# Graph layer: layer norm, masked attention, convolution, gated sum, residual

A Trainium2 kernel in raw Bass, and a series of changes to it. Each change is traced through the code, then its result is given.

The kernel normalises 16 tiles of 128 rows into `x_sb`, splits the result into fp16 high and low halves (`nat_hi`, `nat_lo`), and turns tiles 0 to 9 on the tensor engine and tiles 10 to 15 by DMA transpose into `h0t_hi` and `h0t_lo`, which are views of slots 16 to 23 of `e_hi` and `e_lo`. `wide` multiplies the turned tiles by the weights for the attention values and scores, while `b_pair` and `b_products` form the convolution side from the adjacency blocks in `adj16`. A main loop of 32 steps builds the masked scores in a `z` ring of three, takes their exponentials on the scalar engine and stores them as halves in 12 double slots for `a_pair`. The output stage joins both sides with tanh-based gates and adds the input, read again into `x_sb`. Each engine runs its own program in order, and hand-written semaphore counts order the engines and DMAs against one another.

## The inputs

The reference program's inputs, by name, type and shape:

~~~text
x: float32 [2048, 256]
adj: float32 [2048, 2048]
L0_gnn_W_sa: float32 [256, 256]
L0_gnn_a_sa: float32 [1, 512]
L0_gnn_W_gcnb: float32 [256, 256]
L0_gnn_b_gcnb: float32 [256]
L0_gnn_Wa: float32 [1, 512]
L0_gnn_ba: float32 [1]
L0_gnn_Wb: float32 [1, 512]
L0_gnn_bb: float32 [1]
~~~

## The kernel

This version passes the check below.

~~~python
from contextlib import ExitStack
import math
import concourse.bass as bass
from concourse import mybir
F32 = mybir.dt.float32
F16 = mybir.dt.float16
ALU = mybir.AluOpType
ACT = mybir.ActivationFunctionType
P = 128
N = 2048
D = 256
NT = N // P
KT = D // P
GT = 4
NG = NT // GT
CW = 512
NC = N // CW
NPAIR = NT // 2
JP = NT // 2
NE = NC * JP
ZRING = 3
LAG = 2
ESLOT = 12
ADJ = 3
AGG = 3
BANK = 512
H_SCALE = 2.0 ** 8
W_SCALE = 2.0 ** 5
PROD = H_SCALE * W_SCALE
MV_SCALE = 2.0 ** 4
E_SCALE = 2.0 ** 15
FAR = 60000.0
LN_EPS = 1e-5
SUM_EPS = 1e-5
SLOPE = 0.01
CA, CB, SL, SR = range(4)
NX = 4
WA = D + NX
WG = D + 2
C_AVEC, C_WT = 0, 4
C_END = C_WT + KT * D
R_BAB, R_BIAS = 0, 2
R_END = R_BIAS + D
WARM = 7
UNITS = ((0, 1), (1, 2), (2, 4), (4, 6), (6, 8), (8, 10), (10, 12), (12, 14), (14, 16))
NU = len(UNITS)
SL_PARTS = ((0, 8), (8, 16))
SL_UNIT = 5
SL_BANKS = (6, 0)
SL_COLS = slice(BANK - P, BANK)
X_PARTS = ((0, 1), (1, 2), (2, 4), (4, 6), (6, 8), (8, 12), (12, 16))
LATE = 3
ONTIME = NPAIR - LATE
NTURN = NU - LATE
WIDE_BANKS = (6, 2, 6, 2, 6, 2, 0, 2)
B_BANKS = (4, 6, 4, 4)
ADJ_PIECES = ((0, 0, 2), (0, 2, 4), (0, 4, 8), (0, 8, 12), (0, 12, 16), (1, 0, 8), (1, 8, 16), (2, 0, 8), (2, 8, 16), (3, 0, 8), (3, 8, 16))
def x_part(u):
    return next(i for i, (lo, hi) in enumerate(X_PARTS) if lo <= UNITS[u][0] < hi)
def piece_of(c, j):
    return next(i for i, (pc, lo, hi) in enumerate(ADJ_PIECES) if pc == c and lo <= j < hi)
def build(nc, x, adj_t, w_wide, w_post, consts, rows, sl_line, out):
    with ExitStack() as ctx:
        def sb(name, shape, dt):
            return ctx.enter_context(nc.sbuf_tensor(name, shape, dt))
        def sem(name):
            return ctx.enter_context(nc.semaphore(name))
        ps = ctx.enter_context(nc.psum_tensor("ps", [P, 8, BANK], F32))
        wa_sb = sb("wa_sb", [P, KT, WG], F32)
        wg_sb = sb("wg_sb", [P, KT, WG], F32)
        c_sb = sb("c_sb", [P, C_END], F32)
        r_sb = sb("r_sb", [P, R_END], F32)
        wa_hi = sb("wa_hi", [P, KT, WA], F16)
        wa_lo = sb("wa_lo", [P, KT, WA], F16)
        wg_hi = sb("wg_hi", [P, KT, WG], F16)
        wg_lo = sb("wg_lo", [P, KT, WG], F16)
        ident = sb("ident", [P, P], F32)
        table = sb("table", [P, 1], F32)
        log_e = sb("log_e", [P, 1], F32)
        log_s = sb("log_s", [P, 1], F32)
        power = sb("power", [P, 2], F32)
        x_sb = sb("x_sb", [P, NT, D], F32)
        stats = sb("stats", [P, NT, 6], F32)
        mean_var = sb("mean_var", [P, NT, 2], F32)
        var_s = sb("var_s", [P, NT], F32)
        neg_mean = sb("neg_mean", [P, NT], F32)
        rstd = sb("rstd", [P, NT], F32)
        shift = sb("shift", [P, NT], F32)
        nat_hi = sb("nat_hi", [P, NT, D], F16)
        nat_lo = sb("nat_lo", [P, NT, D], F16)
        mv_hi = sb("mv_hi", [P, NT, D + 2], F16)
        mv_lo = sb("mv_lo", [P, NT, D + 2], F16)
        exs = sb("exs", [P, NT, NX], F32)
        factor_l = sb("factor_l", [P, NT], F32)
        scale_a = sb("scale_a", [P, NT], F32)
        column = sb("column", [P, NT], F32)
        eps_col = sb("eps_col", [P, NT], F32)
        gate_c = sb("gate_c", [P, NT, 2], F32)
        sl_row = sb("sl_row", [P, N], F32)
        adj16 = sb("adj16", [P, ADJ, NT, CW], F16)
        e_hi = sb("e_hi", [P, 2 * ESLOT, CW], F16)
        e_lo = sb("e_lo", [P, 2 * ESLOT, CW], F16)
        h0t_hi = e_hi[:, 16:24, :].rearrange("p s (a k n) -> p (s a) k n", k=KT, n=P)
        h0t_lo = e_lo[:, 16:24, :].rearrange("p s (a k n) -> p (s a) k n", k=KT, n=P)
        zeros = e_hi[:, 0, :]
        z = sb("z", [P, ZRING, 2, CW], F32)
        far = sb("far", [P, 2, 2, CW], F16)
        agg_hi = sb("agg_hi", [P, AGG, KT, CW], F16)
        agg_lo = sb("agg_lo", [P, AGG, KT, CW], F16)
        gate_in = sb("gate_in", [P, 2, 2, 2], F32)
        gate_t = sb("gate_t", [P, 2, 2, 2], F32)
        gate_b = sb("gate_b", [P, 2, 2], F32)
        den = sb("den", [P, 2, 2], F32)
        rden = sb("rden", [P, 2, 2], F32)
        weight_a = sb("weight_a", [P, 2, 2], F32)
        part_b = sb("part_b", [P, 2, D], F32)
        sl_turn = [c_sb[0:hi - lo, C_WT + h * P:C_WT + (h + 1) * P] for h, (lo, hi) in enumerate(SL_PARTS)]
        gated_b = sb("gated_b", [P, 2, 2, D], F32)
        logit = sb("logit", [P, 2, 2, D], F32)
        res = sb("res", [P, 2, 2, D], F32)
        x_landed = [sem(f"x_landed{i}") for i in range(len(X_PARTS))]
        x_back = [sem(f"x_back{g}") for g in range(NG)]
        wa_landed = sem("wa_landed")
        wg_landed = sem("wg_landed")
        rows_landed = sem("rows_landed")
        adj_landed = [sem(f"adj_landed{i}") for i in range(len(ADJ_PIECES))]
        res_free = [sem(f"res_free{s}") for s in range(2)]
        ident_ready = sem("ident_ready")
        consts_ready = sem("consts_ready")
        c_landed = sem("c_landed")
        wl_product = sem("wl_product")
        zeros_ready = sem("zeros_ready")
        wa_high = sem("wa_high")
        wl_high = sem("wl_high")
        wa_low = sem("wa_low")
        wa_ready = sem("wa_ready")
        wg_high = sem("wg_high")
        wg_ready = sem("wg_ready")
        stats_done = sem("stats_done")
        moments_done = sem("moments_done")
        var_ready = sem("var_ready")
        rstd_ready = sem("rstd_ready")
        norm_ready = sem("norm_ready")
        h0_done = sem("h0_done")
        nat_high = sem("nat_high")
        nat_ready = sem("nat_ready")
        turned = sem("turned")
        h0t_high = sem("h0t_high")
        h0t_ready = sem("h0t_ready")
        h0t_landed = [sem(f"h0t_landed{p}") for p in range(ONTIME, NPAIR)]
        wide_product = sem("wide_product")
        exs_ready = sem("exs_ready")
        factors_done = sem("factors_done")
        scales_ready = sem("scales_ready")
        mv_high = sem("mv_high")
        mv_ready = sem("mv_ready")
        column_done = sem("column_done")
        column_high = sem("column_high")
        narrow_ready = sem("narrow_ready")
        sl_turned = sem("sl_turned")
        sl_moved = sem("sl_moved")
        sl_stored = [sem(f"sl_stored{h}") for h in range(2)]
        sl_ready = [sem(f"sl_ready{h}") for h in range(2)]
        xh_ready = sem("xh_ready")
        b_done = sem("b_done")
        agg_high = sem("agg_high")
        agg_ready = sem("agg_ready")
        far_ready = sem("far_ready")
        z_done = sem("z_done")
        exp_done = sem("exp_done")
        e_high = sem("e_high")
        e_ready = sem("e_ready")
        e_used = sem("e_used")
        post_product = sem("post_product")
        gate_arg = sem("gate_arg")
        b_read = sem("b_read")
        gate_tanh = sem("gate_tanh")
        gate_b_done = sem("gate_b_done")
        b_gated = sem("b_gated")
        a_done = sem("a_done")
        den_done = sem("den_done")
        rden_done = sem("rden_done")
        weight_done = sem("weight_done")
        a_read = sem("a_read")
        tanh_done = sem("tanh_done")
        res_ready = sem("res_ready")
        wt_sb = c_sb[:, C_WT:C_END].rearrange("p (k d) -> p k d", k=KT)
        wl_bank = ps[:, 7, 0:2 * KT].rearrange("p (k n) -> p k n", k=KT)
        last_halves = (slice(D // 2, D), slice(0, D // 2))
        last_banks = (3, 1)
        def turn_bank(u):
            n = (UNITS[u][1] - UNITS[u][0]) * P
            return ps[:, u % 2, 0:KT * n].rearrange("p (t k n) -> p t k n", k=KT, n=P)
        def h0t_tiles(tile, u):
            return tile[:, UNITS[u][0]:UNITS[u][1], :, :]
        def wide_bank(t):
            return WIDE_BANKS[t // 2] + t % 2
        block = ctx.enter_context(nc.Block())
        @block.sync
        def _(sp):
            def load_x(i):
                lo, hi = X_PARTS[i]
                sp.dma_start(x_sb[:, lo:hi, :], x[:, lo:hi, :]).then_inc(x_landed[i], 16)
            load_x(0)
            load_x(1)
            load_x(2)
            sp.dma_start(wa_sb[:, :, :], w_wide).then_inc(wa_landed, 16)
            sp.dma_start(c_sb[:, :], consts).then_inc(c_landed, 16)
            load_x(3)
            sp.wait_ge(x_landed[2], 16)
            load_x(4)
            sp.wait_ge(x_landed[3], 16)
            load_x(5)
            sp.wait_ge(x_landed[4], 16)
            load_x(6)
            sp.wait_ge(x_landed[6], 16)
            sp.dma_start(wg_sb[:, :, :], w_post).then_inc(wg_landed, 16)
            sp.dma_start(r_sb[:, :], rows).then_inc(rows_landed, 16)
            def sl_store(h):
                lo, hi = SL_PARTS[h]
                sp.wait_ge(sl_moved, h + 1)
                sp.dma_start(sl_line[lo * P:hi * P].rearrange("(t i) -> t i", i=P), sl_turn[h]).then_inc(sl_stored[h], 16)
            def sl_spread(h):
                sp.wait_ge(sl_stored[h], 16)
                part = slice(SL_PARTS[h][0] * P, SL_PARTS[h][1] * P)
                sp.dma_start(sl_row[:, part], sl_line[part].partition_broadcast(P)).then_inc(sl_ready[h], 16)
            def turn_by_dma(p):
                ts = slice(2 * p, 2 * p + 2)
                for have, nat, h0t in ((nat_high, nat_hi, h0t_hi), (nat_ready, nat_lo, h0t_lo)):
                    sp.wait_ge(have, p + 1)
                    sp.dma_start(h0t[:, ts, :, :].rearrange("p t k n -> p (t k) n"),
                                 nat[:, ts, :].rearrange("p t d -> p (t d)"),
                                 transpose=True).then_inc(h0t_landed[p - ONTIME], 16)
            sp.wait_ge(adj_landed[piece_of(0, NT - 1)], 16)
            turn_by_dma(ONTIME)
            sl_store(0)
            turn_by_dma(ONTIME + 1)
            sl_spread(0)
            for p in range(ONTIME + 2, NPAIR):
                turn_by_dma(p)
            for p in range(ONTIME, NPAIR):
                sp.wait_ge(h0t_landed[p - ONTIME], 32)
            sp.wait_ge(turned, NTURN)
            sp.wait_ge(nat_ready, NPAIR)
            for g in range(NG):
                ts = slice(g * GT, (g + 1) * GT)
                sp.dma_start(x_sb[:, ts, :], x[:, ts, :]).then_inc(x_back[g], 16)
            sl_store(1)
            sl_spread(1)
            for p in range(NPAIR - 1):
                sp.wait_ge(res_ready, p + 1)
                sp.dma_start(out[:, 2 * p:2 * p + 2, :], res[:, p % 2, :, :]).then_inc(res_free[p % 2], 16)
            sp.wait_ge(res_ready, NPAIR)
            sp.dma_start(out[:, NT - 2, :], res[:, 1, 0, :]).then_inc(res_free[1], 16)
            for k, cols in enumerate(last_halves):
                sp.wait_ge(res_ready, NPAIR + 1 + k)
                sp.dma_start(out[:, NT - 1, cols], res[:, 1, 1, cols]).then_inc(res_free[1], 16)
            sp.wait_ge(res_free[0], 16 * (NPAIR // 2))
            sp.wait_ge(res_free[1], 16 * (NPAIR // 2 + 2))
        @block.gpsimd
        def _(pool):
            def load_adj(i):
                c, lo, hi = ADJ_PIECES[i]
                pool.dma_start(adj16[:, c % ADJ, lo:hi, :], adj_t[c, :, lo:hi, :]).then_inc(adj_landed[i], 16)
            def norms(u):
                ts = slice(*UNITS[u])
                pool.wait_ge(var_ready, u + 1)
                pool.tensor_tensor(rstd[:, ts], var_s[:, ts], power[:, 0:UNITS[u][1] - UNITS[u][0]], ALU.pow).then_inc(rstd_ready, 1)
                pool.wait_ge(rstd_ready, u + 1)
                pool.tensor_tensor(shift[:, ts], neg_mean[:, ts], rstd[:, ts], ALU.mult).then_inc(norm_ready, 1)
            pool.memset(power[:, :], -0.5).then_inc(ident_ready, 1)
            pool.memset(ident[:, :], 0.0).then_inc(ident_ready, 1)
            pool.wait_ge(ident_ready, 2)
            pool.affine_select(out=ident[:, :], in_=ident[:, :], compare_op=ALU.not_equal, fill=1.0,
                               base=0, pattern=[[-1, P]], channel_multiplier=1).then_inc(ident_ready, 1)
            pool.wait_ge(x_landed[0], 16)
            load_adj(0)
            norms(0)
            norms(1)
            load_adj(1)
            norms(2)
            load_adj(2)
            norms(3)
            load_adj(3)
            norms(4)
            load_adj(4)
            norms(5)
            load_adj(5)
            norms(6)
            norms(7)
            norms(8)
            for p in range(ONTIME, NPAIR):
                pool.wait_ge(h0t_landed[p - ONTIME], 32)
            load_adj(6)
            load_adj(7)
            load_adj(8)
            pool.wait_ge(scales_ready, NPAIR)
            pool.tensor_scalar(column[:, :], scale_a[:, :], PROD, None, ALU.mult).then_inc(column_done, 1)
            pool.wait_ge(column_done, 1)
            pool.tensor_copy(mv_hi[:, :, D], column[:, :]).then_inc(column_high, 1)
            pool.wait_ge(column_high, 1)
            pool.tensor_tensor(mv_lo[:, :, D], column[:, :], mv_hi[:, :, D], ALU.subtract).then_inc(narrow_ready, 1)
            pool.wait_ge(factors_done, 1)
            pool.tensor_scalar(eps_col[:, :], factor_l[:, :], SUM_EPS * E_SCALE * MV_SCALE, None, ALU.mult)
            pool.wait_ge(rows_landed, 16)
            for m in range(2):
                ins = pool.tensor_scalar(gate_c[:, :, m], exs[:, :, CA + m], r_sb[:, R_BAB + m:R_BAB + m + 1], None, ALU.add)
            ins.then_inc(narrow_ready, 1)
            pool.wait_ge(b_done, 1)
            pool.wait_ge(far_ready, JP)
            load_adj(9)
            load_adj(10)
        @block.scalar
        def _(act):
            def h0_tiles(u):
                act.wait_ge(norm_ready, u + 1)
                for t in range(*UNITS[u]):
                    act.activation(x_sb[:, t, :], x_sb[:, t, :], ACT.Relu, bias=shift[:, t:t + 1],
                                   scale=rstd[:, t:t + 1]).then_inc(h0_done, 1)
            def h0t_highs(u):
                act.wait_ge(turned, u + 1)
                act.activation(h0t_tiles(h0t_hi, u), turn_bank(u), ACT.Copy).then_inc(h0t_high, 1)
            def nat_highs(p):
                ts = slice(2 * p, 2 * p + 2)
                act.wait_ge(h0_done, 2 * p + 2)
                act.activation(nat_hi[:, ts, :], x_sb[:, ts, :], ACT.Copy).then_inc(nat_high, 1)
            def mv_highs(p):
                act.wait_ge(exs_ready, p + 1)
                if p == SL_UNIT - 1:
                    sl_lines(0)
                act.activation(scale_a[:, 2 * p:2 * p + 2], exs[:, 2 * p:2 * p + 2, SR], ACT.Exp, bias=log_s[:, 0:1],
                               scale=-SLOPE).then_inc(scales_ready, 1)
                act.wait_ge(scales_ready, p + 1)
                for t in range(2 * p, 2 * p + 2):
                    act.activation(mv_hi[:, t, 0:D], ps[:, wide_bank(t), 0:D], ACT.Copy,
                                   scale=scale_a[:, t:t + 1]).then_inc(mv_high, 1)
            def sl_lines(h):
                act.wait_ge(sl_turned, h + 1)
                act.activation(sl_turn[h], ps[0:SL_PARTS[h][1] - SL_PARTS[h][0], SL_BANKS[h], SL_COLS], ACT.Copy).then_inc(sl_moved, 1)
            def agg_highs(c):
                act.wait_ge(b_done, c + 1)
                if c >= AGG:
                    act.wait_ge(post_product, 2 * (c - AGG) + 2)
                bank = B_BANKS[c]
                act.activation(agg_hi[:, c % AGG, :, :], ps[:, bank:bank + 2, :], ACT.Copy, scale=1.0 / H_SCALE)\
                    .then_inc(agg_high, 1)
            def act_exp(n):
                act.wait_ge(z_done, n + 1)
                act.activation(z[:, n % ZRING, :, :], z[:, n % ZRING, :, :], ACT.Exp, bias=log_e[:, 0:1],
                               scale=SLOPE - 1.0).then_inc(exp_done, 1)
            def act_high(n):
                if n >= ESLOT:
                    act.wait_ge(e_used, n - ESLOT + 1)
                elif n == 8:
                    act.wait_ge(wide_product, NT)
                act.wait_ge(exp_done, n + 1)
                s = 2 * (n % ESLOT)
                act.activation(e_hi[:, s:s + 2, :], z[:, n % ZRING, :, :], ACT.Copy).then_inc(e_high, 1)
            def half_added(g):
                xs = x_sb[:, g * GT:(g + 1) * GT, :]
                act.wait_ge(x_back[g], 16)
                act.activation(xs, xs, ACT.Copy, bias=0.5).then_inc(xh_ready, 1)
            def gates(p):
                act.wait_ge(gate_arg, p + 1)
                if p >= 2:
                    act.wait_ge(weight_done, p - 1)
                act.activation(gate_t[:, p % 2, :, :], gate_in[:, p % 2, :, :], ACT.Tanh, scale=0.5).then_inc(gate_tanh, 1)
            def gated(p):
                act.wait_ge(b_read, p + 1)
                act.wait_ge(gate_b_done, p + 1)
                if p >= 2:
                    act.wait_ge(a_read, p - 1)
                for q in range(2):
                    ins = act.activation(gated_b[:, p % 2, q, :], part_b[:, q, :], ACT.Copy, scale=gate_b[:, p % 2, q:q + 1])
                ins.then_inc(b_gated, 1)
            def squashed(p, n, q=slice(0, 2), cols=slice(0, D)):
                act.wait_ge(a_read, n + 1)
                act.activation(logit[:, p % 2, q, cols], logit[:, p % 2, q, cols], ACT.Tanh, scale=0.25).then_inc(tanh_done, 1)
            act.wait_ge(consts_ready, 1)
            act.activation(table[:, :], log_e[:, :], ACT.Exp)
            h0_tiles(0)
            h0_tiles(1)
            h0t_highs(0)
            h0t_highs(1)
            h0_tiles(2)
            nat_highs(0)
            nat_highs(1)
            h0t_highs(2)
            mv_highs(0)
            h0_tiles(3)
            nat_highs(2)
            for p in range(1, NPAIR):
                if p + 2 < NTURN:
                    h0t_highs(p + 2)
                if p + 2 < NPAIR:
                    h0_tiles(p + 3)
                    nat_highs(p + 2)
                if p < ONTIME:
                    mv_highs(p)
            agg_highs(0)
            act.wait_ge(wg_landed, 16)
            act.activation(wg_hi[:, :, :], wg_sb[:, :, :], ACT.Copy, scale=W_SCALE).then_inc(wg_high, 1)
            for n in range(NE):
                act_exp(n)
                if n >= 1:
                    act_high(n - 1)
                if n == 2:
                    mv_highs(5)
                if n == 3:
                    mv_highs(6)
                if n == 5:
                    mv_highs(7)
                    act.activation(factor_l[:, :], exs[:, :, SL], ACT.Exp, scale=SLOPE).then_inc(factors_done, 1)
                if n in (4, 7, 8, 9):
                    half_added((4, 7, 8, 9).index(n))
                if n == 6:
                    agg_highs(1)
                    sl_lines(1)
                if n == 10:
                    agg_highs(2)
                    gates(0)
                if n == 11:
                    gated(0)
                if n == 13:
                    gates(1)
                if n == 14:
                    gated(1)
                    squashed(0, 0)
                if n == 16:
                    squashed(1, 1)
                if n == 19:
                    agg_highs(3)
                for p in range(2, 6):
                    if n == 4 * p + 10:
                        gates(p)
                    if n == 4 * p + 11:
                        gated(p)
                    if n == 4 * p + 14 and n < NE:
                        squashed(p, p)
            act_high(NE - 1)
            for p in range(2, 6):
                if 4 * p + 10 >= NE:
                    gates(p)
                if 4 * p + 11 >= NE:
                    gated(p)
                if 4 * p + 14 >= NE:
                    squashed(p, p)
            gates(6)
            gated(6)
            squashed(6, 6)
            gates(7)
            gated(7)
            squashed(7, 7, slice(0, 1))
            for k, cols in enumerate(last_halves):
                squashed(7, 8 + k, slice(1, 2), cols)
        @block.vector
        def _(dve):
            dve.memset(zeros, 0.0).then_inc(zeros_ready, 1)
            dve.memset(log_e[:, :], math.log(E_SCALE))
            dve.memset(log_s[:, :], math.log(MV_SCALE / PROD)).then_inc(consts_ready, 1)
            def moments(u):
                lo, hi = UNITS[u]
                dve.wait_ge(x_landed[x_part(u)], 16)
                for t in range(lo, hi):
                    dve.bn_stats(stats[:, t, :], x_sb[:, t, :]).then_inc(stats_done, 1)
                for t in range(lo, hi):
                    dve.wait_ge(stats_done, t + 1)
                    dve.bn_aggr(mean_var[:, t, :], stats[:, t, :]).then_inc(moments_done, 1)
                dve.wait_ge(moments_done, hi)
                dve.tensor_scalar(neg_mean[:, lo:hi], mean_var[:, lo:hi, 0], -1.0, None, ALU.mult)
                dve.tensor_scalar(var_s[:, lo:hi], mean_var[:, lo:hi, 1], LN_EPS, H_SCALE ** -2, ALU.add, ALU.mult)\
                    .then_inc(var_ready, 1)
            def w_wide():
                dve.wait_ge(wa_landed, 16)
                dve.tensor_scalar(wa_hi[:, :, 0:WG], wa_sb[:, :, :], W_SCALE, None, ALU.mult).then_inc(wa_high, 1)
                dve.wait_ge(wa_high, 1)
                dve.scalar_tensor_tensor(out=wa_lo[:, :, 0:WG], in0=wa_sb[:, :, :], scalar=W_SCALE, in1=wa_hi[:, :, 0:WG],
                                         op0=ALU.mult, op1=ALU.subtract).then_inc(wa_low, 1)
            def w_scores():
                dve.wait_ge(wl_product, 1)
                dve.tensor_scalar(wa_hi[:, :, WG:WA], wl_bank, W_SCALE, None, ALU.mult).then_inc(wl_high, 1)
                dve.wait_ge(wl_high, 1)
                dve.scalar_tensor_tensor(out=wa_lo[:, :, WG:WA], in0=wl_bank, scalar=W_SCALE, in1=wa_hi[:, :, WG:WA],
                                         op0=ALU.mult, op1=ALU.subtract).then_inc(wa_ready, 1)
            def w_post_low():
                dve.wait_ge(wg_high, 1)
                dve.scalar_tensor_tensor(out=wg_lo[:, :, :], in0=wg_sb[:, :, :], scalar=W_SCALE, in1=wg_hi[:, :, :],
                                         op0=ALU.mult, op1=ALU.subtract).then_inc(wg_ready, 1)
            def h0t_lows(u):
                dve.wait_ge(h0t_high, u + 1)
                dve.tensor_tensor(h0t_tiles(h0t_lo, u), turn_bank(u), h0t_tiles(h0t_hi, u), ALU.subtract).then_inc(h0t_ready, 1)
            def nat_lows(p):
                ts = slice(2 * p, 2 * p + 2)
                dve.wait_ge(nat_high, p + 1)
                dve.tensor_tensor(nat_lo[:, ts, :], x_sb[:, ts, :], nat_hi[:, ts, :], ALU.subtract).then_inc(nat_ready, 1)
            def narrow_results(p):
                bank = wide_bank(2 * p)
                dve.wait_ge(wide_product, 2 * p + 2)
                dve.tensor_scalar(exs[:, 2 * p:2 * p + 2, :], ps[:, bank:bank + 2, D:D + NX], 1.0 / PROD, None, ALU.mult)\
                    .then_inc(exs_ready, 1)
            def mv_lows(p):
                for t in range(2 * p, 2 * p + 2):
                    dve.wait_ge(mv_high, t + 1)
                    dve.scalar_tensor_tensor(out=mv_lo[:, t, 0:D], in0=ps[:, wide_bank(t), 0:D],
                                             scalar=scale_a[:, t:t + 1], in1=mv_hi[:, t, 0:D],
                                             op0=ALU.mult, op1=ALU.subtract).then_inc(mv_ready, 1)
            def agg_lows(c):
                dve.wait_ge(agg_high, c + 1)
                bank = B_BANKS[c]
                dve.scalar_tensor_tensor(out=agg_lo[:, c % AGG, :, :], in0=ps[:, bank:bank + 2, :], scalar=1.0 / H_SCALE,
                                         in1=agg_hi[:, c % AGG, :, :], op0=ALU.mult, op1=ALU.subtract).then_inc(agg_ready, 1)
            def dve_far(n):
                c, j = n // JP, 2 * (n % JP)
                dve.wait_ge(adj_landed[piece_of(c, j)], 16)
                if n >= 2:
                    dve.wait_ge(z_done, n - 1)
                dve.tensor_scalar(far[:, n % 2, :, :], adj16[:, c % ADJ, j:j + 2, :], -FAR, FAR, ALU.mult, ALU.add)\
                    .then_inc(far_ready, 1)
            def dve_z(n):
                c, j = n // JP, 2 * (n % JP)
                if j == 0:
                    dve.wait_ge(sl_ready[c // 2], 16)
                if n >= ZRING:
                    dve.wait_ge(e_ready, n - ZRING + 1)
                dve.wait_ge(far_ready, n + 1)
                for u in range(2):
                    ins = dve.scalar_tensor_tensor(out=z[:, n % ZRING, u, :], in0=sl_row[:, c * CW:(c + 1) * CW],
                                                   scalar=exs[:, j + u, SR:SR + 1], in1=far[:, n % 2, u, :],
                                                   op0=ALU.add, op1=ALU.max)
                ins.then_inc(z_done, 1)
            def dve_low(n):
                dve.wait_ge(e_high, n + 1)
                s = 2 * (n % ESLOT)
                dve.tensor_tensor(e_lo[:, s:s + 2, :], z[:, n % ZRING, :, :], e_hi[:, s:s + 2, :], ALU.subtract)\
                    .then_inc(e_ready, 1)
            def b_parts(p):
                dve.wait_ge(post_product, p + 1)
                if p == 0:
                    dve.wait_ge(narrow_ready, 2)
                if p >= 2:
                    dve.wait_ge(gate_tanh, p - 1)
                dve.scalar_tensor_tensor(out=gate_in[:, p % 2, :, :], in0=ps[:, 6:8, D:D + 2], scalar=1.0 / W_SCALE,
                                         in1=gate_c[:, 2 * p:2 * p + 2, :], op0=ALU.mult, op1=ALU.add).then_inc(gate_arg, 1)
                if p >= 1:
                    dve.wait_ge(b_gated, p)
                bias = r_sb[:, R_BIAS:R_BIAS + D].rearrange("p (o d) -> p o d", o=1).broadcast_to([P, 2, D])
                dve.scalar_tensor_tensor(out=part_b[:, :, :], in0=ps[:, 6:8, 0:D], scalar=1.0 / W_SCALE, in1=bias,
                                         op0=ALU.mult, op1=ALU.add).then_inc(b_read, 1)
            def b_gates(p):
                dve.wait_ge(gate_tanh, p + 1)
                if p >= 2:
                    dve.wait_ge(b_gated, p - 1)
                dve.tensor_scalar(gate_b[:, p % 2, :], gate_t[:, p % 2, :, 1], 1.0, None, ALU.add).then_inc(gate_b_done, 1)
            def a_weights(p, n, done, q=slice(0, 2)):
                s = p % 2
                ts = slice(2 * p + q.start, 2 * p + q.stop)
                banks = slice(2 * s + q.start, 2 * s + q.stop)
                dve.wait_ge(a_done, done)
                dve.tensor_tensor(den[:, s, q], ps[:, banks, D], eps_col[:, ts], ALU.add).then_inc(den_done, 1)
                dve.wait_ge(den_done, n + 1)
                dve.reciprocal(rden[:, s, q], den[:, s, q]).then_inc(rden_done, 1)
                dve.wait_ge(rden_done, n + 1)
                dve.scalar_tensor_tensor(out=weight_a[:, s, q], in0=gate_t[:, s, q, 0], scalar=1.0, in1=rden[:, s, q],
                                         op0=ALU.add, op1=ALU.mult).then_inc(weight_done, 1)
            def logits(p, n, q=range(2)):
                s = p % 2
                dve.wait_ge(weight_done, n + 1)
                dve.wait_ge(b_gated, p + 1)
                if p >= 2:
                    dve.wait_ge(res_ready, p - 1)
                for qq in q:
                    ins = dve.scalar_tensor_tensor(out=logit[:, s, qq, :], in0=ps[:, 2 * s + qq, 0:D],
                                                   scalar=weight_a[:, s, qq:qq + 1], in1=gated_b[:, s, qq, :],
                                                   op0=ALU.mult, op1=ALU.add)
                ins.then_inc(a_read, 1)
            def results(p, n, q=slice(0, 2), cols=slice(0, D)):
                s = p % 2
                dve.wait_ge(tanh_done, n + 1)
                if p >= 2:
                    dve.wait_ge(res_free[s], 16 * (p // 2))
                if p == 0:
                    dve.wait_ge(xh_ready, NG)
                ts = slice(2 * p + q.start, 2 * p + q.stop)
                dve.scalar_tensor_tensor(out=res[:, s, q, cols], in0=logit[:, s, q, cols], scalar=0.5, in1=x_sb[:, ts, cols],
                                         op0=ALU.mult, op1=ALU.add).then_inc(res_ready, 1)
            def a_side(p):
                a_weights(p, p, p + 1)
                logits(p, p)
            moments(0)
            moments(1)
            moments(2)
            w_wide()
            h0t_lows(0)
            h0t_lows(1)
            w_scores()
            nat_lows(0)
            moments(3)
            narrow_results(0)
            nat_lows(1)
            h0t_lows(2)
            moments(4)
            mv_lows(0)
            for p in range(1, NPAIR):
                if p + 1 < NPAIR:
                    nat_lows(p + 1)
                if 1 < p <= ONTIME:
                    mv_lows(p - 1)
                if p + 4 < NU:
                    moments(p + 4)
                if p < ONTIME:
                    narrow_results(p)
                if p + 2 < NTURN:
                    h0t_lows(p + 2)
            agg_lows(0)
            w_post_low()
            dve_far(0)
            for n in range(NE):
                if n + 1 < NE:
                    dve_far(n + 1)
                dve_z(n)
                if n >= LAG:
                    dve_low(n - LAG)
                if n == 2:
                    narrow_results(5)
                if n == 3:
                    mv_lows(5)
                    narrow_results(6)
                if n == 4:
                    mv_lows(6)
                if n == 5:
                    narrow_results(7)
                if n == 6:
                    mv_lows(7)
                if n == 7:
                    agg_lows(1)
                if n == 10:
                    b_parts(0)
                    agg_lows(2)
                if n == 11:
                    b_gates(0)
                if n == 13:
                    a_side(0)
                    b_parts(1)
                if n == 14:
                    b_gates(1)
                if n == 15:
                    results(0, 0)
                    a_side(1)
                if n == 17:
                    results(1, 1)
                if n == 20:
                    agg_lows(3)
                for p in range(2, 6):
                    if n == 4 * p + 10:
                        b_parts(p)
                    if n == 4 * p + 11:
                        b_gates(p)
                    if n == 4 * p + 13:
                        a_side(p)
                    if n == 4 * p + 15:
                        results(p, p)
            for n in range(NE - LAG, NE):
                dve_low(n)
            for p in range(2, 6):
                if 4 * p + 10 >= NE:
                    b_parts(p)
                if 4 * p + 11 >= NE:
                    b_gates(p)
                if 4 * p + 13 >= NE:
                    a_side(p)
                if 4 * p + 15 >= NE:
                    results(p, p)
            b_parts(6)
            b_gates(6)
            a_side(6)
            results(6, 6)
            b_parts(7)
            b_gates(7)
            a_weights(7, 7, 8, slice(0, 1))
            logits(7, 7, range(1))
            results(7, 7, slice(0, 1))
            a_weights(7, 8, 9, slice(1, 2))
            for k, cols in enumerate(last_halves):
                dve.wait_ge(weight_done, 9)
                dve.wait_ge(a_done, 9 + k)
                dve.scalar_tensor_tensor(out=logit[:, 1, 1, cols], in0=ps[:, last_banks[k], cols],
                                         scalar=weight_a[:, 1, 1:2], in1=gated_b[:, 1, 1, cols],
                                         op0=ALU.mult, op1=ALU.add).then_inc(a_read, 1)
                results(7, 8 + k, slice(1, 2), cols)
        @block.tensor
        def _(pe):
            three = [(k, a, b) for k in range(KT) for a, b in ((0, 0), (0, 1), (1, 0))]
            h0t = (h0t_hi, h0t_lo)
            wa2 = (wa_hi, wa_lo)
            wg2 = (wg_hi, wg_lo)
            nat = (nat_hi, nat_lo)
            agg = (agg_hi, agg_lo)
            def turn(u):
                if u >= 2:
                    pe.wait_ge(h0t_ready, u - 1)
                for t in range(*UNITS[u]):
                    pe.wait_ge(h0_done, t + 1)
                    for k in range(KT):
                        ins = pe.transpose(turn_bank(u)[:, t - UNITS[u][0], k, :], x_sb[:, t, k * P:(k + 1) * P], ident[:, :])
                ins.then_inc(turned, 1)
            def wide_part(t, cols):
                for i, (k, a, b) in enumerate(three):
                    ins = pe.matmul(ps[:, wide_bank(t), cols], h0t[a][:, t, k, :],
                                    wa2[b][:, k, cols], start=(i == 0), stop=(i == len(three) - 1))
                return ins
            def wide(u):
                if u < NTURN:
                    pe.wait_ge(h0t_ready, u + 1)
                else:
                    pe.wait_ge(h0t_landed[u - NTURN], 32)
                if u == 1:
                    pe.wait_ge(wa_ready, 1)
                for t in range(*UNITS[u]):
                    if t >= 4:
                        pe.wait_ge(mv_ready, t - 3)
                    if t == UNITS[SL_UNIT][0]:
                        sl_lines(0)
                    wide_part(t, slice(0, WA)).then_inc(wide_product, 1)
            def sl_lines(h):
                lo, hi = SL_PARTS[h]
                pe.wait_ge(exs_ready, hi // 2)
                pe.transpose(ps[0:hi - lo, SL_BANKS[h], SL_COLS], exs[:, lo:hi, SL], ident[:, :]).then_inc(sl_turned, 1)
            def b_half(c, j, h):
                for k in range(KT):
                    ins = pe.matmul(ps[:, B_BANKS[c] + k, :], nat[h][:, j, k * P:(k + 1) * P],
                                    adj16[:, c % ADJ, j, :], start=(j == 0 and h == 0), stop=(j == NT - 1 and h == 1))
                if j == NT - 1 and h == 1:
                    ins.then_inc(b_done, 1)
            def b_pair(p):
                for h in range(2):
                    pe.wait_ge((nat_high, nat_ready)[h], p + 1)
                    for j in range(2 * p, 2 * p + 2):
                        if h == 0:
                            pe.wait_ge(adj_landed[piece_of(0, j)], 16)
                        b_half(0, j, h)
            def b_products(c, j0, j1):
                if j0 == 0 and c == 1:
                    pe.wait_ge(mv_ready, 2 * ONTIME)
                if j0 == 0 and c >= 2:
                    pe.wait_ge(agg_ready, 1 if c == 2 else 3)
                for j in range(j0, j1):
                    pe.wait_ge(adj_landed[piece_of(c, j)], 16)
                    b_half(c, j, 0)
                    b_half(c, j, 1)
            def post(p):
                c, pr = p // 2, p % 2
                if p == 0:
                    pe.wait_ge(wg_ready, 1)
                    pe.wait_ge(agg_ready, 2)
                else:
                    pe.wait_ge(b_read, p)
                    pe.wait_ge(agg_ready, c + 1)
                for q in range(2):
                    cols = slice((2 * pr + q) * P, (2 * pr + q + 1) * P)
                    for i, (k, a, b) in enumerate(three):
                        ins = pe.matmul(ps[:, 6 + q, 0:WG], agg[a][:, c % AGG, k, cols], wg2[b][:, k, :],
                                        start=(i == 0), stop=(i == len(three) - 1))
                ins.then_inc(post_product, 1)
            def a_products(bank, c, j, tile, cols=slice(0, D + 1)):
                s = (2 * (c * JP + j // 2)) % (2 * ESLOT) + j % 2
                i1 = slice(tile * P, (tile + 1) * P)
                pe.matmul(ps[:, bank, cols], e_hi[:, s, i1], mv_lo[:, j, cols], start=(j == 0), stop=False)
                pe.matmul(ps[:, bank, cols], e_hi[:, s, i1], mv_hi[:, j, cols], start=False, stop=False)
                return pe.matmul(ps[:, bank, cols], e_lo[:, s, i1], mv_hi[:, j, cols], start=False, stop=(j == NT - 1))
            def a_pair(p):
                c, pr = p // 2, p % 2
                if p == 0:
                    pe.wait_ge(sl_moved, 2)
                    pe.wait_ge(narrow_ready, 1)
                    pe.wait_ge(mv_ready, NT)
                if p >= 2:
                    pe.wait_ge(a_read, p - 1)
                for j in range(NT):
                    if j % 2 == 0 and pr == 0:
                        pe.wait_ge(e_ready, c * JP + j // 2 + 1)
                    for q in range(2):
                        ins = a_products(2 * (p % 2) + q, c, j, 2 * pr + q)
                    if j == NT - 1:
                        ins.then_inc(a_done, 1)
                    elif j % 2 == 1 and pr == 1:
                        ins.then_inc(e_used, 1)
                    if j == NT // 2:
                        post(p)
            def last_pair():
                p, c = NPAIR - 1, NC - 1
                pe.wait_ge(a_read, p - 1)
                for j in range(NT):
                    ins = a_products(2, c, j, 2)
                    if j == NT // 2:
                        post(p)
                ins.then_inc(a_done, 1)
                for k, cols in enumerate(last_halves):
                    if k == 1:
                        pe.wait_ge(a_read, p)
                    width = D // 2 + (1 if k == 0 else 0)
                    for j in range(NT):
                        ins = a_products(last_banks[k], c, j, 3, slice(cols.start, cols.start + width))
                    ins.then_inc(a_done, 1)
            def warm(count, cols=BANK):
                for i in range(count):
                    pe.matmul(ps[:, 6, 0:cols], zeros[:, 0:P], zeros[:, 0:cols], start=True, stop=True)
            pe.wait_ge(zeros_ready, 1)
            warm(WARM)
            pe.wait_ge(stats_done, 1)
            warm(1)
            pe.wait_ge(var_ready, 1)
            warm(2)
            pe.wait_ge(norm_ready, 1)
            warm(1)
            pe.wait_ge(ident_ready, 3)
            turn(0)
            warm(1)
            turn(1)
            pe.wait_ge(c_landed, 16)
            for k in range(KT):
                for m in range(KT):
                    ins = pe.matmul(wl_bank[:, k, :], wt_sb[:, m, k * P:(k + 1) * P],
                                    c_sb[:, C_AVEC + 2 * m:C_AVEC + 2 * m + 2], start=(m == 0), stop=(m == KT - 1))
            ins.then_inc(wl_product, 1)
            warm(3, P)
            pe.wait_ge(h0t_ready, 1)
            pe.wait_ge(wa_low, 1)
            wide_part(0, slice(0, WG))
            wide(1)
            wide_part(0, slice(WG, WA)).then_inc(wide_product, 1)
            turn(2)
            b_pair(0)
            for p in range(1, NPAIR):
                b_pair(p)
                if p + 2 < NTURN:
                    turn(p + 2)
                if p + 1 < NTURN:
                    wide(p + 1)
            b_products(1, 0, 8)
            wide(6)
            b_products(1, 8, 12)
            pe.wait_ge(h0t_ready, NTURN)
            wide(7)
            b_products(1, 12, 16)
            wide(8)
            b_products(2, 0, 4)
            sl_lines(1)
            b_products(2, 4, 16)
            a_pair(0)
            a_pair(1)
            b_products(3, 0, 16)
            for p in range(2, NPAIR - 1):
                a_pair(p)
            last_pair()
def kernel(x, adj, L0_gnn_W_sa, L0_gnn_a_sa, L0_gnn_W_gcnb, L0_gnn_b_gcnb, L0_gnn_Wa, L0_gnn_ba, L0_gnn_Wb, L0_gnn_bb):
    import numpy as np
    import concourse.bacc as bacc
    from concourse.bass_utils import run_bass_kernel_spmd
    x, adj, w_sa, a_sa, w_g, b_g, w_a, b_a, w_b, b_b = (np.asarray(a) for a in (
        x, adj, L0_gnn_W_sa, L0_gnn_a_sa, L0_gnn_W_gcnb, L0_gnn_b_gcnb, L0_gnn_Wa, L0_gnn_ba, L0_gnn_Wb, L0_gnn_bb))
    left = np.stack([w_a.reshape(2, D)[0], w_b.reshape(2, D)[0]], axis=1)
    right = np.stack([w_a.reshape(2, D)[1], w_b.reshape(2, D)[1]], axis=1)
    w_wide = np.concatenate([w_sa, right], axis=1).reshape(KT, P, WG).transpose(1, 0, 2)
    w_post = np.concatenate([w_g, left], axis=1).reshape(KT, P, WG).transpose(1, 0, 2)
    wt = w_sa.T.reshape(KT, P, D).transpose(1, 0, 2).reshape(P, KT * D)
    a_vec = a_sa.reshape(2, KT, P).transpose(2, 1, 0).reshape(P, 2 * KT)
    consts = np.concatenate([a_vec, wt], axis=1)
    rows = np.concatenate([np.broadcast_to(v.reshape(1, -1), (P, v.size)) for v in (b_a, b_b, b_g)], axis=1)
    x_l = x.reshape(NT, P, D).transpose(1, 0, 2)
    adj_t = adj.reshape(NC, CW, NT, P).transpose(0, 3, 2, 1)
    arrays = {"x": x_l, "adj_t": adj_t, "w_wide": w_wide, "w_post": w_post, "consts": consts, "rows": rows}
    arrays = {f"in_{k}": np.ascontiguousarray(v) for k, v in arrays.items()}
    nc = bacc.Bacc("TRN2", target_bir_lowering=False, num_devices=1)
    args = [nc.dram_tensor(k, v.shape, mybir.dt.from_np(v.dtype), kind="ExternalInput").ap() for k, v in arrays.items()]
    out = nc.dram_tensor("out", (P, NT, D), F32, kind="ExternalOutput").ap()
    sl_line = nc.dram_tensor("sl_line", (N,), F32, kind="Internal").ap()
    build(nc, *args, sl_line, out)
    got = run_bass_kernel_spmd(nc, [arrays], core_ids=[0])
    return np.asarray(got.results[0]["out"]).transpose(1, 0, 2).reshape(N, D)
~~~

## The check

Each version is built for the chip and then run in the instruction-level simulator with its race detector on. The run must end, and the outputs must be finite and agree with the reference within bounds. A version can fail by a data race (a PSUM bank conflict among them), a semaphore race, a deadlock, NaN or inf, wrong values, a read of memory that it has not written, or a refusal by the build. The simulator fills memory that was never written with NaN and refuses most reads of bytes that still belong to an earlier tile.

## Change 1, to the kernel above

~~~diff
--- before.py
+++ after.py
@@ -114,7 +114,8 @@
         rden = sb("rden", [P, 2, 2], F32)
         weight_a = sb("weight_a", [P, 2, 2], F32)
         part_b = sb("part_b", [P, 2, D], F32)
-        sl_turn = [c_sb[0:hi - lo, C_WT + h * P:C_WT + (h + 1) * P] for h, (lo, hi) in enumerate(SL_PARTS)]
+        sl_lanes = sb("sl_lanes", [P, 2, P], F32)
+        sl_turn = [sl_lanes[0:hi - lo, h, :] for h, (lo, hi) in enumerate(SL_PARTS)]
         gated_b = sb("gated_b", [P, 2, 2, D], F32)
         logit = sb("logit", [P, 2, 2, D], F32)
         res = sb("res", [P, 2, 2, D], F32)
@@ -231,7 +232,6 @@
                     sp.dma_start(h0t[:, ts, :, :].rearrange("p t k n -> p (t k) n"),
                                  nat[:, ts, :].rearrange("p t d -> p (t d)"),
                                  transpose=True).then_inc(h0t_landed[p - ONTIME], 16)
-            sp.wait_ge(adj_landed[piece_of(0, NT - 1)], 16)
             turn_by_dma(ONTIME)
             sl_store(0)
             turn_by_dma(ONTIME + 1)
~~~

The change gives `sl_turn` its own buffer, `sl_lanes`, in place of a part of `c_sb`, and drops the sync queue's wait on `adj_landed` before `turn_by_dma(ONTIME)`. Two things are to be checked: whether the transposes into `h0t_hi` and `h0t_lo` are ordered by their remaining waits against every conflicting access, and whether all SBUF tensors, `sl_lanes` included, fit in a partition.

`turn_by_dma(p)` runs for pairs 5 to 7 and awaits `nat_high`, then `nat_ready`, at `p + 1` before it reads each half. Tile t of `h0t_hi` lies in slot 16 + t // 2 of `e_hi`, so the transposes write slots 21 to 23. `h0t_highs` fills slots 16 to 20, `wide` awaits 32 on `h0t_landed` for a late pair, and `act_high(10)` and `act_high(11)`, which reuse slots 20 to 23, stand behind `act.wait_ge(wide_product, NT)`. `dve_low` follows them through `e_high`. This place holds.

The Trainium skill's page "SBUF — State Buffer" gives 224 KiB a partition less 16 KiB of descriptor scratch: 212,992 bytes. Without any padding, `wa_sb` to `gate_c` take 62,588 bytes, `sl_row` 8,192, `adj16` 49,152, `e_hi` and `e_lo` 49,152, `z` and `far` 16,384, both `agg` tensors 12,288, `gate_in` to `weight_a` 128, `part_b` 2,048.

That is 199,932. `sl_lanes` adds 1,024, `gated_b` and `logit` 8,192, making 209,148. At most 3,844 bytes remain and `res` needs 4,096, so its allocation is refused.

Verdict: the build refuses it.

Result: the version was refused by the build.

~~~text
AssertionError: ran out of SBUF while allocating tensor res (dt.float32[128, 2, 2, 256]); need 4096B, have 3360B (base=225984, top=229344)
  line 877, in kernel: build(nc, *args, sl_line, out)
  line 121, in build: res = sb("res", [P, 2, 2, D], F32)
  line 65, in sb: return ctx.enter_context(nc.sbuf_tensor(name, shape, dt))
~~~

## Change 2, to the kernel above

~~~diff
--- before.py
+++ after.py
@@ -231,7 +231,6 @@
                     sp.dma_start(h0t[:, ts, :, :].rearrange("p t k n -> p (t k) n"),
                                  nat[:, ts, :].rearrange("p t d -> p (t d)"),
                                  transpose=True).then_inc(h0t_landed[p - ONTIME], 16)
-            sp.wait_ge(adj_landed[piece_of(0, NT - 1)], 16)
             turn_by_dma(ONTIME)
             sl_store(0)
             turn_by_dma(ONTIME + 1)
~~~

The change removes the sync queue's wait for the last piece of the first adjacency block before the DMA transposes start. Two things are to be checked: whether the remaining waits in `turn_by_dma` cover all that its transposes read from `nat_hi` and `nat_lo` and overwrite in `h0t_hi` and `h0t_lo`, and whether every reader of `adj16` waits on `adj_landed` by itself.

`turn_by_dma(p)` runs for pairs 5 to 7. `sp.wait_ge(have, p + 1)` holds each transpose until `nat_high`, or `nat_ready`, has counted pair p, and nothing rewrites `nat_hi` or `nat_lo` afterwards. Pair p goes to slot 16 + p of `e_hi` and `e_lo`, so slots 21 to 23. `h0t_highs` and `h0t_lows` cover units 0 to 5, slots 16 to 20, and `zeros` is slot 0. `wide(6)` to `wide(8)` each await 32, both transposes of 16. `act_high(10)` and `act_high(11)` reuse slots 20 to 23 behind `act.wait_ge(wide_product, NT)`, and `dve_low` follows through `e_high`. Every conflict is ordered.

`adj16` is read in `b_pair`, behind `pe.wait_ge(adj_landed[piece_of(0, j)], 16)`, in `b_products`, behind the same wait for its own c, and in `dve_far`, behind `dve.wait_ge(adj_landed[piece_of(c, j)], 16)`. Pieces have even bounds, so one wait covers j and j + 1. No reader leaned on the sync queue.

Adjacency loads may now overlap the transposes. The Trainium skill's page "DMA: Bandwidth & Descriptors" asks nothing of a transpose beside ordinary DMAs, and all DMA transposes are on the one sync stream.

Verdict: it passes the check.

Result: the version passed the check.

## Change 3, to the kernel above

~~~diff
--- before.py
+++ after.py
@@ -603,14 +603,14 @@
             for p in range(1, NPAIR):
                 if p + 1 < NPAIR:
                     nat_lows(p + 1)
-                if 1 < p <= ONTIME:
+                if p > 1:
                     mv_lows(p - 1)
                 if p + 4 < NU:
                     moments(p + 4)
-                if p < ONTIME:
-                    narrow_results(p)
-                if p + 2 < NTURN:
+                narrow_results(p)
+                if p + 1 < NPAIR:
                     h0t_lows(p + 2)
+            mv_lows(NPAIR - 1)
             agg_lows(0)
             w_post_low()
             dve_far(0)
@@ -620,17 +620,6 @@
                 dve_z(n)
                 if n >= LAG:
                     dve_low(n - LAG)
-                if n == 2:
-                    narrow_results(5)
-                if n == 3:
-                    mv_lows(5)
-                    narrow_results(6)
-                if n == 4:
-                    mv_lows(6)
-                if n == 5:
-                    narrow_results(7)
-                if n == 6:
-                    mv_lows(7)
                 if n == 7:
                     agg_lows(1)
                 if n == 10:
~~~

The change moves the vector engine's `narrow_results` and `mv_lows` for pairs 5 to 7 ahead of the main loop, and calls `h0t_lows` for every unit. Two things are to be checked: whether `mv_high` can reach the counts that `mv_lows` awaits before the vector engine issues its first `dve_z`, and whether `h0t_high` reaches the count that each `h0t_lows` awaits.

`mv_lows(5)` now runs at p = 6 and awaits `mv_high` at 11. `mv_highs(0)` to `mv_highs(4)` give 10. `mv_highs(5)` stands at `if n == 2:` in the scalar loop, behind `act_exp(0)`, which awaits `z_done` at 1, and `dve_z(0)` lies behind `mv_lows(5)` on the vector queue. That is a circle, but it lies at p = 6.

`h0t_lows(p + 2)` now runs for p = 1 to 6, so at p = 4 it is `h0t_lows(6)`, with `dve.wait_ge(h0t_high, u + 1)` asking for 7. The scalar engine calls `h0t_highs` for units 0, 1 and 2, and under `if p + 2 < NTURN:` for units 3, 4 and 5. Six increments exist, so the vector queue halts at p = 4, before that circle.

By then `nat_lows(0)` to `nat_lows(5)` have brought `nat_ready` to 6. `nat_lows(6)` is behind the halted wait. `b_pair(6)` and `turn_by_dma(6)` await `nat_ready` at 7, `b_done` is never posted, and `agg_highs(0)` stops the scalar engine. No engine can move.

Verdict: it deadlocks.

Result: the version deadlocked.

~~~text
DeadlockException: Deadlock detected!
simulate(): machine quiescent with 37 timeline(s) still parked — deadlock:
  core 0 I-1426: parked on DeviceAcquire { device: Engine { engine: PE, component: WAIT_STAGE }, role: OTHER, parts: DeviceParts { mask: 65535, mode: 0 } }
  core 0 I-1426: parked on SemWait { wait: SyncWait { sync_type: semaphore, id: 145, ant_name: Some("nat_ready"), wait_mode: sem_ge_imm, wait_value: Some(7), wait_reg: None }, receive_overhead_ns: 29 }
  core 0 I-1427: parked on DeviceAcquire { device: Engine { engine: PE, component: WAIT_STAGE }, role: OTHER, parts: DeviceParts { mask: 65535, mode: 0 } }
  core 0 I-1428: parked on DeviceAcquire { device: Engine { engine: PE, component: WAIT_STAGE }, role: OTHER, parts: DeviceParts { mask: 65535, mode: 0 } }
[cut]
~~~

## Change 4, on top of change 2

~~~diff
--- before.py
+++ after.py
@@ -389,32 +389,26 @@
             h0_tiles(3)
             nat_highs(2)
             for p in range(1, NPAIR):
-                if p + 2 < NTURN:
+                if p + 1 < NPAIR:
                     h0t_highs(p + 2)
                 if p + 2 < NPAIR:
                     h0_tiles(p + 3)
                     nat_highs(p + 2)
-                if p < ONTIME:
-                    mv_highs(p)
+                mv_highs(p)
+            act.activation(factor_l[:, :], exs[:, :, SL], ACT.Exp, scale=SLOPE).then_inc(factors_done, 1)
             agg_highs(0)
+            sl_lines(1)
             act.wait_ge(wg_landed, 16)
             act.activation(wg_hi[:, :, :], wg_sb[:, :, :], ACT.Copy, scale=W_SCALE).then_inc(wg_high, 1)
             for n in range(NE):
                 act_exp(n)
                 if n >= 1:
                     act_high(n - 1)
-                if n == 2:
-                    mv_highs(5)
-                if n == 3:
-                    mv_highs(6)
-                if n == 5:
-                    mv_highs(7)
-                    act.activation(factor_l[:, :], exs[:, :, SL], ACT.Exp, scale=SLOPE).then_inc(factors_done, 1)
-                if n in (4, 7, 8, 9):
-                    half_added((4, 7, 8, 9).index(n))
+                if n in (2, 3, 4):
+                    half_added(n - 2)
                 if n == 6:
                     agg_highs(1)
-                    sl_lines(1)
+                    half_added(3)
                 if n == 10:
                     agg_highs(2)
                     gates(0)
~~~

The change runs `h0t_highs` for all units and every `mv_highs`, `factor_l` and `sl_lines(1)` before the scalar engine's main loop, and moves the `half_added` calls earlier. Two things are to be checked: whether `turned` reaches the count that each `h0t_highs` awaits, and whether `exs_ready` can reach the counts for pairs 5 to 7 before the scalar engine issues `act_exp(0)`.

`h0t_highs(p + 2)` is now called for p = 1 to 6, so at p = 4 the scalar queue meets `h0t_highs(6)` and awaits `turned` at 7. `turn(u)` adds one to `turned`, and the tensor engine calls it for units 0, 1 and 2, then under `if p + 2 < NTURN:` for 3, 4 and 5. The count ends at 6, and the scalar queue halts there.

`nat_highs(0)` to `nat_highs(5)` have run, so `nat_high` is 6, and `nat_highs(6)` comes after the halted wait in the same trip. `b_pair(6)` and `nat_lows(6)` each await `nat_high` at 7, and `sl_store(0)`, which stands before `turn_by_dma(6)`, awaits `sl_moved` at 1 from the `sl_lines(0)` in `mv_highs(4)`, also after the halted wait. The tensor, vector and sync queues stop, and gpsimd waits on the landing of pair 6.

The second place holds another circle. `mv_highs(5)` at p = 5 awaits `exs_ready` at 6, but `narrow_results(0)` to `narrow_results(4)` give 5. `narrow_results(5)` stands in the vector engine's main loop, behind `agg_lows(0)`, which awaits `agg_high` from `agg_highs(0)`, now behind `mv_highs(5)`. That lies one trip later, so the wait on `turned` is met first.

Verdict: it deadlocks.

Result: the version deadlocked.

~~~text
DeadlockException: Deadlock detected!
simulate(): machine quiescent with 17 timeline(s) still parked — deadlock:
  core 0 I-1418: parked on SemWait { wait: SyncWait { sync_type: semaphore, id: 144, ant_name: Some("nat_high"), wait_mode: sem_ge_imm, wait_value: Some(7), wait_reg: None }, receive_overhead_ns: 12 }
  core 0 I-171: parked on SemWait { wait: SyncWait { sync_type: semaphore, id: 150, ant_name: Some("h0t_landed6"), wait_mode: sem_ge_imm, wait_value: Some(32), wait_reg: None }, receive_overhead_ns: 8 }
  core 0 I-258: parked on SemWait { wait: SyncWait { sync_type: semaphore, id: 146, ant_name: Some("turned"), wait_mode: sem_ge_imm, wait_value: Some(7), wait_reg: None }, receive_overhead_ns: 8 }
[cut]
~~~
